# A change to a kernel

A Trainium2 kernel in raw Bass. Each change is traced through the code before it is run; then its result is given, and at the end why.

## The inputs

From the reference program:

~~~python
kernel_name = 'mk_adj_resnorm_d1_adj_64_1c9e1d'
_drawn_inputs = setup_inputs
def setup_inputs(seed: int = 0):
    np.random.seed(seed)
    _w = jnp.asarray
    def _rec_inputs():
        import jax
        import jax.numpy as jnp
        _gk = jax.random.key(seed)
        x = -0.0001071 + 1.001 * jax.random.normal(jax.random.fold_in(_gk, 1), (8, 3000, 64), jnp.float32)
        _w = (1.0 + jnp.arange(3000, dtype=jnp.float32)) ** -0.5
        _w = _w / _w.mean()
        _pij = jnp.clip(0.00133333 * _w[:, None] * _w[None, :], 0.0, 1.0)
        _a = jax.random.uniform(jax.random.fold_in(_gk, 2), (8, 3000, 3000)) < _pij
        _af = _a.astype(jnp.float32)
        adj = _af
        return x, adj
    x, adj = _rec_inputs()
    def _L0_gnn_setup():
        import jax, jax.numpy as jnp
        import numpy as np
        B, N, F = (2, 3000, 64)
        H, OUT, ATT = (4, 16, 16)
        DENSITY = 0.01
        key = jax.random.key(seed)
        ks = jax.random.split(key, 6)
        h = jax.random.normal(ks[0], (B, N, F), dtype=jnp.float32)
        a = (jax.random.uniform(ks[1], (B, N, N)) < DENSITY).astype(jnp.float32)
        glorot = lambda k, shape: jax.random.uniform(k, shape, jnp.float32, -1.0, 1.0) * jnp.sqrt(6.0 / (shape[-2] + shape[-1]))
        kernel = glorot(ks[2], (H, F, OUT))
        attention_kernel = glorot(ks[3], (H, F, ATT))
        attention_kernel_2 = glorot(ks[4], (H, F, ATT))
        bias = jax.random.normal(ks[5], (1, 1, H, OUT), dtype=jnp.float32) * 0.01
        return {'h': h, 'a': a, 'kernel': kernel, 'attention_kernel': attention_kernel, 'attention_kernel_2': attention_kernel_2, 'bias': bias}
    _L0_gnn_all = _L0_gnn_setup()
    _L0_gnn_in = {k: v for k, v in _L0_gnn_all.items() if k in ('kernel', 'attention_kernel', 'attention_kernel_2', 'bias', )}
    del _L0_gnn_all
    return {
        "x": x,
        "adj": adj,
        "L0_gnn_kernel": _L0_gnn_in["kernel"],
        "L0_gnn_attention_kernel": _L0_gnn_in["attention_kernel"],
        "L0_gnn_attention_kernel_2": _L0_gnn_in["attention_kernel_2"],
        "L0_gnn_bias": _L0_gnn_in["bias"],
    }
def setup_inputs(seed=0):
    import zlib
    import numpy as np
    out = dict(_drawn_inputs(seed))
    spreads = {}
    factors = {'L0_gnn_bias': 8.0}
    for name, (base, spread) in spreads.items():
        noise = np.random.default_rng([zlib.crc32(name.encode()), seed]).standard_normal(out[name].shape)
        drawn = base * np.exp(spread * noise) if base else spread * noise
        out[name] = jnp.asarray(drawn.astype(out[name].dtype))
    for name, factor in factors.items():
        out[name] = (out[name] * factor).astype(out[name].dtype)
    return out
~~~

## The kernel

This version passes the check below. Lines that stand in the diff are not repeated here, as marked.

~~~python
import concourse.bass as bass
from concourse import mybir
from contextlib import ExitStack
B, N, F = 8, 3000, 64
HEADS, OUT, ATT = 4, 16, 16
ROWS = 125
TILES = N // ROWS
PAIRS = TILES // 2
ALL_TILES = B * TILES
UNITS = ALL_TILES * HEADS
SPAN = 500
# ... lines 12 to 25 stand in the diff
    ALU, ACT, AX = mybir.AluOpType, mybir.ActivationFunctionType, mybir.AxisListType
# ... lines 27 to 36 stand in the diff
            return ctx.enter_context(nc.sbuf_tensor(name, shape, dt))
        def sem(name):
            return ctx.enter_context(nc.semaphore(name))
        ident = sb("ident", [128, 128])
        stack = sb("stack", [128, VW])
        w_qk = sb("w_qk", [F, 2 * HEADS * ATT])
# ... lines 43 to 58 stand in the diff
        neg_max = sb("neg_max", [ROWS, HEADS])
        shift = sb("shift", [ROWS, HEADS])
        sums = sb("sums", [128, 2, HEADS, ROWS])
        x_in = sb("x_in", [ROWS, 2, F])
        den = sb("den", [ROWS, 2, HEADS])
        attended = sb("attended", [ROWS, 2, F])
        pre = sb("pre", [ROWS, F])
        pre2 = sb("pre2", [ROWS, 2, F])
        bn = sb("bn", [ROWS, 2, 6])
        moments = sb("moments", [ROWS, 2, 2])
        spread = sb("spread", [ROWS, 2, 2])
        y_out = sb("y_out", [ROWS, 2, F])
        bank = [ctx.enter_context(nc.psum_tensor(f"bank{i}", [128, 2 if i < 2 else 1, 512], fp32))
                for i in range(6)]
        scores_ps = [bank[0], bank[1]]
        transposed_ps = [bank[2], bank[3]]
        sums_ps = bank[4]
        final_ps = bank[5]
# ... lines 77 to 83 stand in the diff
        prep_first = sem("prep_first")
        prep_rest = sem("prep_rest")
        prep_second = sem("prep_second")
# ... lines 87 to 93 stand in the diff
        q_loaded = [sem(f"q_loaded{j}") for j in range(2)]
        adj_loaded = [sem(f"adj_loaded{j}") for j in range(2)]
        x_loaded = [sem(f"x_loaded{j}") for j in range(2)]
        out_stored = [sem(f"out_stored{j}") for j in range(2)]
        pen_ready = sem("pen_ready")
        scores_ready = sem("scores_ready")
        masked_ready = sem("masked_ready")
# ... lines 101 to 106 stand in the diff
        weighted_done = sem("weighted_done")
        sums_copied = sem("sums_copied")
        final_ready = sem("final_ready")
        den_step = sem("den_step")
        attended_ready = sem("attended_ready")
        bn_ready = sem("bn_ready")
        moments_ready = sem("moments_ready")
        out_step = sem("out_step")
        block = ctx.enter_context(nc.Block())
        def all_pairs(engine, body):
            body(0, 0, True)
            with engine.Fori(1, PAIRS) as p:
                body(0, p, False)
            with engine.Fori(1, B) as b:
# ... lines 121 to 126 stand in the diff
        @block.sync
        def _(sp):
            sp.dma_start(w_qk[:, 0:64].rearrange("f (h d) -> f h d", h=HEADS),
                         w_self.rearrange("h f d -> f h d")).then_inc(const_loaded, 16)
            sp.dma_start(w_qk[:, 64:128].rearrange("f (h d) -> f h d", h=HEADS),
                         w_other.rearrange("h f d -> f h d")).then_inc(const_loaded, 16)
            sp.dma_start(w_v[:, :].rearrange("f (h d) -> f h d", h=HEADS),
                         w_feat.rearrange("h f d -> f h d")).then_inc(const_loaded, 16)
# ... lines 135 to 172 stand in the diff
                        sp.wait_ge(weighted_done, b * (TILES * HEADS * STEPS) - (HEADS - 1 - h) * STEPS)
# ... lines 174 to 207 stand in the diff
                load_first_pair(b, False)
                load_pairs(b)
        @block.gpsimd
        def _(pool):
            pool.memset(ident[:, :], 0.0).then_inc(const_made, 1)
            pool.memset(minus_half[:, :], -0.5).then_inc(const_made, 1)
            pool.memset(v_prep[:, :, :, :], 0.0).then_inc(const_made, 1)
            pool.wait_ge(const_made, 3)
            pool.memset(v_prep[:, :, :, OUT:OUT + 1], 1.0).then_inc(const_made, 1)
# ... lines 217 to 268 stand in the diff
                        act.wait_ge(prep_v, b * 3)
# ... lines 270 to 355 stand in the diff
                    dve.wait_ge(prep_v, b * 3 + s + 1)
                    dve.tensor_copy(
# ... lines 358 to 398 stand in the diff
                dve.wait_ge(den_step, 2 * i + 1)
                dve.reciprocal(den[:, j, :], den[:, j, :]).then_inc(den_step, 1)
                dve.wait_ge(den_step, 2 * i + 2)
                dve.tensor_tensor(
                    attended[:, j, :].rearrange("p (h o) -> p h o", h=HEADS),
                    final_ps[0:ROWS, 0, 0:HEADS * VW].rearrange("p (h c) -> p h c", h=HEADS)[:, :, 0:OUT],
# ... lines 405 to 411 stand in the diff
            def pair(b, p, first):
                for j in range(2):
# ... lines 414 to 447 stand in the diff
                    for t in range(8):
                        last = pe.matmul(bank[4 + s % 2][0:ROWS, 0, t * 64:(t + 1) * 64],
# ... lines 450 to 458 stand in the diff
            pe.sem_inc(final_ready, 1)
# ... lines 460 to 466 stand in the diff
                    lo = (2 * g + c) * SPAN
                    last = pe.matmul(scores_ps[(h * GROUPS + g) % 2][0:ROWS, c, 0:SPAN],
                                     q_sb[:, j, h, :], k_sb[:, h, lo:lo + SPAN], start=True, stop=True)
# ... lines 470 to 483 stand in the diff
                if s == 0:
                    if b is not None:
                        pe.wait_ge(v_loaded[h], (b + 1) * 16)
                    if not (isinstance(v, int) and v < 1):
                        pe.wait_ge(sums_copied, v)
                pe.wait_ge(copied_ready, n + 1)
                buf = (2 * h + s) % COPIES
                for c in range(BLOCKS):
                    last = pe.matmul(sums_ps[32 * c:32 * c + VW, 0, 0:ROWS], v_sb[:, h, s * BLOCKS + c, :],
                                     probsT[:, buf, c * ROWS:(c + 1) * ROWS],
                                     start=(s == 0), stop=(s == STEPS - 1), tile_position=(0, 32 * c))
                last.then_inc(weighted_done, 1)
# ... lines 496 to 502 stand in the diff
                last.then_inc(final_ready, 1)
            def lagged(v, h, k, b, before):
                transposes(v, h, k)
                if k > 0:
                    weighted(v, h, k - 1, b)
                elif before:
                    weighted(v - 1, (h - 1) % HEADS, STEPS - 1, b)
            def pair(b, p, first):
# ... lines 511 to 530 stand in the diff
            final(ALL_TILES - 1, 1, False)
_INS = ["x", "adj", "L0_gnn_kernel", "L0_gnn_attention_kernel", "L0_gnn_attention_kernel_2", "L0_gnn_bias"]
def kernel(**inputs):
    import numpy as _np
    import concourse.bacc as _bacc
    from concourse import mybir as _mybir
    from concourse.bass_utils import run_bass_kernel_spmd as _run
    nc = _bacc.Bacc("TRN2", target_bir_lowering=False, num_devices=1)
    arrays, args = {}, []
    for name in _INS:
        a = _np.ascontiguousarray(inputs[name])
        arrays[f"in_{name}"] = a
        args.append(nc.dram_tensor(f"in_{name}", a.shape, _mybir.dt.from_np(a.dtype), kind="ExternalInput").ap())
    out = nc.dram_tensor("out_0", (B, N, F), _mybir.dt.from_np(_np.dtype("float32")), kind="ExternalOutput").ap()
    gat_kernel(nc, *args, out)
    r = _run(nc, [arrays], core_ids=[0])
    return r.results[0]["out_0"]
~~~

## The check

Each version is built for the chip and then run in the instruction-level simulator with its race detector on. The run must end, and the outputs must be finite and agree with the reference within bounds. A version can fail by a data race, a semaphore race, a deadlock, NaN or inf, wrong values, a read of memory that it has not written, or a refusal by the build. The simulator fills memory that was never written with NaN and refuses most reads of bytes that still belong to an earlier tile. The race detector takes semaphore waits and drains, with what follows from them, as order. Queue order serves between TensorE's matmuls and transposes, except in the row-tile case below; on another engine it does not order a compute instruction's write after an earlier compute instruction's read, whatever the distance. It also counts as data races, when nothing orders them, two engines on one PSUM bank and 32-partition quadrant, reads included; two matmuls from different row tiles of one tiling mode into one bank and quadrant; and two Pool instructions in which different Q7 cores both read or both write the same 16 partitions, the cores being counted from each operand's start partition. A wait on an engine's compute instruction covers its earlier compute instructions. Most reads of SBUF or PSUM bytes last written under another tensor's name are refused, padding included.

## Change 1, to the kernel above

~~~diff
--- before.py
+++ after.py
@@ -12,14 +12,15 @@
 GROUPS = N // (2 * SPAN)
 BLOCKS = 4
 STEPS = TILES // BLOCKS
-LAG = 2
+LAG = 3
+RELU_COLS = 1000
 COPIES = 4
 PENALTY = 3.0e37
 FLOOR = -1.0e30
 SLOPE = 0.2
 EPS = 1e-5
-K_PART = (0, 1, 2, 0, 1, 2, 0, 1)
-Q_PART = (0, 0, 0, 1, 1, 1, 2, 2)
+Q_PART = (0, 1, 2, 0, 1, 2, 0, 1)
+K_PART = (0, 0, 0, 1, 1, 1, 2, 2)
 VW = 32
 def gat_kernel(nc, x, adj, w_feat, w_self, w_other, bias, out):
     fp32, bf16 = mybir.dt.float32, mybir.dt.bfloat16
@@ -27,10 +28,10 @@
     x_rows = x.rearrange("b n f -> (b n) f")
     adj_rows = adj.rearrange("b n m -> (b n) m")
     out_rows = out.rearrange("b n f -> (b n) f")
-    q_dram = nc.dram_tensor("q_parts", [B, HEADS, 128, N], bf16, kind="Internal").ap()
-    k_dram = nc.dram_tensor("k_parts", [B, HEADS, 128, N], bf16, kind="Internal").ap()
+    qk_dram = nc.dram_tensor("qk_parts", [B, 2, HEADS, 3, ATT, N], bf16, kind="Internal").ap()
     v_dram = nc.dram_tensor("values", [B, HEADS, ROWS, TILES * VW], fp32, kind="Internal").ap()
-    q_parts = q_dram.rearrange("b h p n -> (b h p) n")
+    qk_rows = qk_dram.rearrange("b s h t d n -> (b s h t d) n")
+    HEAD_ROWS = 3 * ATT
     ctx = ExitStack()
     with ctx:
         def sb(name, shape, dt=fp32):
@@ -43,16 +44,17 @@
         w_v = sb("w_v", [F, HEADS * OUT])
         bias_rows = sb("bias_rows", [ROWS, HEADS * OUT])
         minus_half = sb("minus_half", [ROWS, 1])
-        x_all = sb("x_all", [ROWS, TILES, F])
-        xT = sb("xT", [F, N])
-        parts = sb("parts", [128, 3, N], bf16)
-        rest = sb("rest", [128, N])
+        parts = sb("parts", [128, 2, 3, N], bf16)
         v_prep = sb("v_prep", [ROWS, HEADS, TILES, VW])
         k_sb = sb("k_sb", [128, HEADS, N], bf16)
         v_sb = sb("v_sb", [ROWS, HEADS, TILES, VW])
         q_sb = sb("q_sb", [128, 2, HEADS, ROWS], bf16)
         pen = sb("pen", [ROWS, 2, N])
-        probs = sb("probs", [ROWS, HEADS, N])
+        probs = sb("probs", [128, HEADS, N])
+        relu = sb("relu", [ROWS, 2, RELU_COLS])
+        rest = probs[:, 0, :]
+        xT = probs[0:F, 1, :]
+        x_all = [probs[0:ROWS, 2 + c, 0:TILES * F].rearrange("p (t f) -> p t f", t=TILES) for c in range(2)]
         probsT = sb("probsT", [ROWS, COPIES, BLOCKS * ROWS])
         group_max = sb("group_max", [ROWS, HEADS, GROUPS])
         row_max = sb("row_max", [ROWS, HEADS])
@@ -77,7 +79,7 @@
         const_loaded = sem("const_loaded")
         const_made = sem("const_made")
         stack_made = sem("stack_made")
-        x_all_loaded = sem("x_all_loaded")
+        x_all_loaded = [sem(f"x_all_loaded{c}") for c in range(2)]
         prep_xT = sem("prep_xT")
         prep_xT_copied = sem("prep_xT_copied")
         prep_qk = sem("prep_qk")
@@ -87,7 +89,7 @@
         prep_third = sem("prep_third")
         prep_v = sem("prep_v")
         prep_v_copied = sem("prep_v_copied")
-        parts_stored = sem("parts_stored")
+        parts_stored = [sem(f"parts_stored{c}") for c in range(2)]
         values_stored = sem("values_stored")
         k_loaded = [sem(f"k_loaded{h}") for h in range(HEADS)]
         v_loaded = [sem(f"v_loaded{h}") for h in range(HEADS)]
@@ -101,6 +103,8 @@
         dve_small = sem("dve_small")
         shift_ready = sem("shift_ready")
         leaky_ready = sem("leaky_ready")
+        relu_ready = sem("relu_ready")
+        added_ready = sem("added_ready")
         exp_ready = sem("exp_ready")
         transposed_ready = sem("transposed_ready")
         copied_ready = sem("copied_ready")
@@ -121,6 +125,16 @@
                 with engine.Fori(0, PAIRS) as p:
                     body(b, p, False)
         POOL_STEPS = 6
+        OUT_START = 4 * POOL_STEPS
+        ATTENDED_START = 1
+        def all_graphs(engine, body):
+            for c in range(2):
+                body(c, c, c == 0)
+            with engine.Fori(1, B // 2) as q:
+                for c in range(2):
+                    body(2 * q + c, c, False)
+        def group(g):
+            return slice(2 * g * SPAN, 2 * (g + 1) * SPAN)
         def alone(engine, semaphore, value):
             engine.wait_ge(const_made, 5)
             engine.wait_ge(semaphore, value)
@@ -135,38 +149,62 @@
             sp.dma_start(bias_rows[:, :],
                          bias.rearrange("a b h o -> (a b) (h o)").broadcast_to([ROWS, HEADS * OUT])
                          ).then_inc(const_loaded, 16)
-            def project_graph(b, first):
-                if not first:
-                    sp.wait_ge(prep_xT, b * STEPS)
-                sp.dma_start(x_all[:, :, :],
-                             x_rows[bass.ds(b * N, N), :].rearrange("(t p) f -> p t f", p=ROWS)
-                             ).then_inc(x_all_loaded, 16)
-                sp.wait_ge(prep_first, (b + 1) * STEPS)
-                sp.wait_ge(prep_second, (b + 1) * STEPS)
-                sp.wait_ge(prep_third, (b + 1) * STEPS)
-                for g in range(8):
-                    rows = slice(g * ATT, (g + 1) * ATT)
-                    sp.dma_start(q_dram[bass.ds(b, 1), :, rows, :].rearrange("b h d n -> (b h) d n"),
-                                 parts[0:64, Q_PART[g], :]
-                                 ).then_inc(parts_stored, 16)
-                    sp.dma_start(k_dram[bass.ds(b, 1), :, rows, :].rearrange("b h d n -> (b h) d n"),
-                                 parts[64:128, K_PART[g], :]
-                                 ).then_inc(parts_stored, 16)
+            def load_graph(b, c, first):
+                if not (isinstance(b, int) and b < 2):
+                    sp.wait_ge(prep_xT, (b - 1) * STEPS)
+                sp.dma_start(x_all[c], x_rows[bass.ds(b * N, N), :].rearrange("(t p) f -> p t f", p=ROWS)
+                             ).then_inc(x_all_loaded[c], 16)
+            def store_graph(b, c, first):
+                for t, done in ((0, prep_first), (1, prep_second), (2, prep_third)):
+                    sp.wait_ge(done, (b + 1) * STEPS)
+                    for side in range(2):
+                        sp.dma_start(qk_dram.rearrange("b s h t d n -> (b s) h t d n")
+                                     [bass.ds(2 * b + side, 1), :, t, :, :].rearrange("a h d n -> (a h) d n"),
+                                     parts[64 * side:64 * side + 64, c, t, :]).then_inc(parts_stored[c], 16)
                 sp.wait_ge(prep_v_copied, (b + 1) * 3)
                 sp.dma_start(v_dram.rearrange("b h p c -> (b h) p c")[bass.ds(b * HEADS, HEADS), :, :]
                              .rearrange("h p c -> p h c"),
                              v_prep[:, :, :, :].rearrange("p h t c -> p h (t c)")).then_inc(values_stored, 16)
-            project_graph(0, True)
-            with sp.Fori(1, B) as b:
-                project_graph(b, False)
-            sp.wait_ge(parts_stored, B * 8 * 2 * 16)
+            def load_adj(b, p, j, first):
+                i = b * TILES + 2 * p + j
+                if not first:
+                    sp.wait_ge(masked_ready, (i - 1) * (HEADS * GROUPS))
+                for lo, hi in ((0, 112), (112, ROWS)):
+                    sp.dma_start(pen[lo:hi, j, :], adj_rows[bass.ds(i * ROWS + lo, hi - lo), :]
+                                 ).then_inc(adj_loaded[j], 16)
+            load_graph(0, 0, True)
+            load_graph(1, 1, True)
+            for j in range(2):
+                load_adj(0, 0, j, True)
+            store_graph(0, 0, True)
+            load_graph(2, 0, False)
+            store_graph(1, 1, False)
+            load_graph(3, 1, False)
+            with sp.Fori(1, B // 2 - 1) as q:
+                for c in range(2):
+                    store_graph(2 * q + c, c, False)
+                    load_graph(2 * q + c + 2, c, False)
+            for c in range(2):
+                store_graph(B - 2 + c, c, False)
+            for c in range(2):
+                sp.wait_ge(parts_stored[c], B // 2 * 6 * 16)
             sp.wait_ge(values_stored, B * 16)
+            def load_q(b, p, j):
+                for lo, rows in ((0, 3 * ATT), (3 * ATT, 3 * ATT), (6 * ATT, 2 * ATT)):
+                    sp.dma_start(q_sb[lo:lo + rows, j, :, :],
+                                 qk_rows[bass.ds(b * (2 * HEADS * HEAD_ROWS), HEADS * HEAD_ROWS),
+                                         bass.ds((2 * p + j) * ROWS, ROWS)]
+                                 .rearrange("(h r) n -> r h n", h=HEADS)[0:rows, :, :]
+                                 ).then_inc(q_loaded[j], 16)
             def load_k(b, first):
                 for h in range(HEADS):
                     if not first:
                         sp.wait_ge(scores_ready, b * (TILES * HEADS * GROUPS) - (HEADS - 1 - h) * GROUPS)
-                    sp.dma_start(k_sb[:, h, :], k_dram.rearrange("b h p n -> (b h p) n")
-                                 [bass.ds((b * HEADS + h) * 128, 128), :]).then_inc(k_loaded[h], 16)
+                    for g in range(8):
+                        sp.dma_start(k_sb[g * ATT:(g + 1) * ATT, h, :],
+                                     qk_rows[bass.ds(b * (2 * HEADS * HEAD_ROWS)
+                                                     + ((HEADS + h) * 3 + K_PART[g]) * ATT, ATT), :]
+                                     ).then_inc(k_loaded[h], 16)
             def load_v(b, first):
                 for h in range(HEADS):
                     if not first:
@@ -174,34 +212,20 @@
                     sp.dma_start(v_sb[:, h, :, :].rearrange("p t c -> p (t c)"),
                                  v_dram.rearrange("b h p c -> (b h p) c")
                                  [bass.ds((b * HEADS + h) * ROWS, ROWS), :]).then_inc(v_loaded[h], 16)
-            def load_rows(b, p, j, first):
-                i = b * TILES + 2 * p + j
+            def load_first_pair(b, first):
                 if not first:
-                    sp.wait_ge(masked_ready, (i - 1) * (HEADS * GROUPS))
-                for lo, hi in ((0, 112), (112, ROWS)):
-                    sp.dma_start(pen[lo:hi, j, :], adj_rows[bass.ds(i * ROWS + lo, hi - lo), :]
-                                 ).then_inc(adj_loaded[j], 16)
-                sp.dma_start(q_sb[:, j, :, :],
-                             q_parts[bass.ds(b * (HEADS * 128), HEADS * 128), bass.ds(
-                                 (2 * p + j) * ROWS, ROWS)].rearrange("(h p) n -> p h n", p=128)
-                             ).then_inc(q_loaded[j], 16)
-            def load_x(b, p, j, first):
-                i = b * TILES + 2 * p + j
+                    load_adj(b, 0, 0, False)
+                load_q(b, 0, 0)
+                load_k(b, first)
                 if not first:
-                    sp.wait_ge(out_step, (i - 2) * POOL_STEPS + 3)
-                sp.dma_start(x_in[:, j, :], x_rows[bass.ds(i * ROWS, ROWS), :]).then_inc(x_loaded[j], 16)
-            def load_first_pair(b, first):
-                load_rows(b, 0, 0, first)
-                load_k(b, first)
-                load_x(b, 0, 0, first)
-                load_rows(b, 0, 1, first)
+                    load_adj(b, 0, 1, False)
+                load_q(b, 0, 1)
                 load_v(b, first)
-                load_x(b, 0, 1, first)
             def load_pairs(b):
                 with sp.Fori(1, PAIRS) as p:
                     for j in range(2):
-                        load_rows(b, p, j, False)
-                        load_x(b, p, j, False)
+                        load_adj(b, p, j, False)
+                        load_q(b, p, j)
             load_first_pair(0, True)
             load_pairs(0)
             with sp.Fori(1, B) as b:
@@ -217,52 +241,76 @@
             pool.affine_select(out=ident[:, :], in_=ident[:, :], compare_op=ALU.not_equal, fill=1.0,
                                base=0, pattern=[[-1, 128]], channel_multiplier=1).then_inc(const_made, 1)
             pool.wait_ge(const_loaded, 64)
-            def penalty(p, i, j):
-                alone(pool, adj_loaded[j], (p + 1) * 32)
+            pool.sem_inc(out_step, OUT_START)
+            for j in range(2):
+                pool.dma_start(x_in[:, j, :], x_rows[j * ROWS:(j + 1) * ROWS, :]).then_inc(x_loaded[j], 16)
+            def penalty(i, j, rounds):
+                alone(pool, adj_loaded[j], rounds * 32)
                 pool.tensor_scalar(pen[:, j, :], pen[:, j, :], -1.0, PENALTY, ALU.add, ALU.mult
                                    ).then_inc(pen_ready, 1)
-            def finish(p, i, j, first):
-                base = i * POOL_STEPS
-                pool.wait_ge(attended_ready, i + 1)
-                if not first:
-                    pool.wait_ge(out_step, base)
+            def add_relu(v, h):
+                pool.wait_ge(relu_ready, v + 1)
+                pool.tensor_tensor(probs[0:ROWS, h, 0:RELU_COLS], probs[0:ROWS, h, 0:RELU_COLS],
+                                   relu[:, h % 2, :], ALU.add).then_inc(added_ready, 1)
+            def residual(i, j, rounds, more):
+                base = OUT_START + i * POOL_STEPS
+                pool.wait_ge(attended_ready, i + 1 + ATTENDED_START)
+                pool.wait_ge(out_step, base)
                 pool.tensor_tensor(pre[:, :], attended[:, j, :], bias_rows[:, :], ALU.add).then_inc(out_step, 1)
                 alone(pool, out_step, base + 1)
                 pool.tensor_scalar(pre[:, :], pre[:, :], 0.0, None, ALU.max).then_inc(out_step, 1)
                 pool.wait_ge(out_step, base + 2)
-                pool.wait_ge(x_loaded[j], (p + 1) * 16)
+                pool.wait_ge(x_loaded[j], rounds * 16)
                 pool.tensor_tensor(pre2[:, j, :], pre[:, :], x_in[:, j, :], ALU.add).then_inc(out_step, 1)
+                pool.wait_ge(out_step, base + 3)
+                if more:
+                    pool.dma_start(x_in[:, j, :], x_rows[bass.ds((i + 2) * ROWS, ROWS), :]
+                                   ).then_inc(x_loaded[j], 16)
+            def normalised(i, j, rounds, first):
+                base = OUT_START + i * POOL_STEPS
                 alone(pool, moments_ready, i + 1)
                 pool.tensor_scalar(spread[:, j, 0:1], moments[:, j, 1:2], EPS, None, ALU.add
                                    ).then_inc(out_step, 1)
                 pool.wait_ge(out_step, base + 4)
                 pool.tensor_tensor(spread[:, j, 1:2], spread[:, j, 0:1], minus_half[:, :], ALU.pow
                                    ).then_inc(out_step, 1)
-                pool.wait_ge(out_step, base + 5)
+                alone(pool, out_step, base + 5)
                 if not first:
-                    alone(pool, out_stored[j], p * 16)
+                    alone(pool, out_stored[j], (rounds - 1) * 16)
                 pool.tensor_scalar(y_out[:, j, :], pre2[:, j, :], moments[:, j, 0:1], spread[:, j, 1:2],
                                    ALU.subtract, ALU.mult).then_inc(out_step, 1)
                 pool.wait_ge(out_step, base + 6)
                 pool.dma_start(out_rows[bass.ds(i * ROWS, ROWS), :], y_out[:, j, :]
                                ).then_inc(out_stored[j], 16)
-            penalty(0, 0, 0)
-            penalty(0, 1, 1)
-            penalty(1, 2, 0)
-            finish(0, 0, 0, True)
-            penalty(1, 3, 1)
-            finish(0, 1, 1, True)
-            with pool.Fori(2, ALL_TILES // 2) as p:
+            penalty(0, 0, 1)
+            def pair(p, begin, end):
                 for j in range(2):
-                    penalty(p, 2 * p + j, j)
-                    finish(p - 1, 2 * p - 2 + j, j, False)
+                    i = 2 * p + j
+                    for h in range(HEADS):
+                        if not (begin and i == 0 and h == 0):
+                            add_relu(i * HEADS + h - 1, (h - 1) % HEADS)
+                        if h == 0 and not (begin and i < 3):
+                            normalised(i - 3, 1 - j, p - 1 + j, begin and i < 5)
+                        if h == 1 and not (end and j == 1):
+                            penalty(i + 1, 1 - j, p + 1 + j)
+                        if h == 2 and not (begin and i < 2):
+                            residual(i - 2, j, p, True)
+            pair(0, True, False)
+            pair(1, True, False)
+            pair(2, True, False)
+            with pool.Fori(3, ALL_TILES // 2 - 1) as p:
+                pair(p, False, False)
+            pair(ALL_TILES // 2 - 1, False, True)
+            add_relu(UNITS - 1, HEADS - 1)
+            normalised(ALL_TILES - 3, 1, ALL_TILES // 2 - 1, False)
             for j in range(2):
-                finish(ALL_TILES // 2 - 1, ALL_TILES - 2 + j, j, False)
+                residual(ALL_TILES - 2 + j, j, ALL_TILES // 2, False)
+                normalised(ALL_TILES - 2 + j, j, ALL_TILES // 2, False)
             for j in range(2):
                 pool.wait_ge(out_stored[j], ALL_TILES // 2 * 16)
         @block.scalar
         def _(act):
-            def project_graph(b, first):
+            def project_graph(b, c, first):
                 for s in range(STEPS):
                     act.wait_ge(prep_xT, b * STEPS + s + 1)
                     if s == 0 and not first:
@@ -270,86 +318,83 @@
                         act.wait_ge(prep_qk, b * STEPS)
                     act.activation(xT[:, s * SPAN:(s + 1) * SPAN], bank[2 + s % 2][0:F, 0, 0:SPAN],
                                    ACT.Copy).then_inc(prep_xT_copied, 1)
-                if not first:
-                    act.wait_ge(parts_stored, b * (8 * 2 * 16))
-                for s in range(STEPS):
-                    act.wait_ge(prep_qk, b * STEPS + s + 1)
-                    act.activation(parts[:, 0, s * SPAN:(s + 1) * SPAN], bank[s % 2][:, 0, 0:SPAN],
-                                   ACT.Copy).then_inc(prep_first, 1)
-                    act.wait_ge(prep_rest, b * STEPS + s + 1)
-                    act.activation(parts[:, 1, s * SPAN:(s + 1) * SPAN], rest[:, s * SPAN:(s + 1) * SPAN],
-                                   ACT.Copy).then_inc(prep_second, 1)
-            project_graph(0, True)
-            with act.Fori(1, B) as b:
-                project_graph(b, False)
+                if not (isinstance(b, int) and b < 2):
+                    act.wait_ge(parts_stored[c], (b - c) * (3 * 16))
+                for s in range(STEPS + 1):
+                    if s < STEPS:
+                        act.wait_ge(prep_qk, b * STEPS + s + 1)
+                        act.activation(parts[:, c, 0, s * SPAN:(s + 1) * SPAN],
+                                       bank[s % 2][:, (s // 2) % 2, 0:SPAN], ACT.Copy).then_inc(prep_first, 1)
+                    if s > 0:
+                        act.wait_ge(prep_rest, b * STEPS + s)
+                        act.activation(parts[:, c, 1, (s - 1) * SPAN:s * SPAN],
+                                       rest[:, (s - 1) * SPAN:s * SPAN], ACT.Copy).then_inc(prep_second, 1)
+            all_graphs(act, project_graph)
             def copy_step(v, hv, s):
                 n = v * STEPS + s
                 act.wait_ge(transposed_ready, n + 1)
                 if not (isinstance(n, int) and n < COPIES):
                     act.wait_ge(weighted_done, n - COPIES + 1)
-                act.activation(probsT[:, buf(hv, s), :], transposed_ps[s % 2][0:ROWS, 0, 0:BLOCKS * ROWS],
+                act.activation(probsT[:, (2 * hv + s) % COPIES, :],
+                               transposed_ps[s % 2][0:ROWS, 0, 0:BLOCKS * ROWS],
                                ACT.Copy).then_inc(copied_ready, 1)
-            def buf(hv, s):
-                return (2 * hv + s) % COPIES
-            def exps(u, h):
-                act.wait_ge(leaky_ready, u + 1)
-                act.wait_ge(shift_ready, u + 1)
-                act.activation(probs[:, h, :], probs[:, h, :], ACT.Exp, bias=shift[:, h:h + 1],
-                               scale=1.0 / ATT ** 0.5).then_inc(exp_ready, 1)
-            def copy_sums(u, h, i, j, wait):
-                act.wait_ge(weighted_done, (u + 1) * STEPS)
+            def exps(v, h, g):
+                if g == 0:
+                    act.wait_ge(shift_ready, v + 1)
+                    act.wait_ge(leaky_ready, v + 1)
+                    act.wait_ge(added_ready, v + 1)
+                act.activation(probs[0:ROWS, h, group(g)], probs[0:ROWS, h, group(g)], ACT.Exp,
+                               bias=shift[:, h:h + 1], scale=SLOPE / ATT ** 0.5).then_inc(exp_ready, 1)
+            def relus(v, h):
+                act.wait_ge(masked_ready, v * GROUPS + 1)
+                if not (isinstance(v, int) and v < 2):
+                    act.wait_ge(added_ready, v - 1)
+                act.activation(relu[:, h % 2, :], probs[0:ROWS, h, 0:RELU_COLS], ACT.Relu,
+                               scale=1.0 / SLOPE - 1.0).then_inc(relu_ready, 1)
+            def copy_sums(v, h, i, j, wait):
+                act.wait_ge(weighted_done, (v + 1) * STEPS)
                 if wait:
-                    act.wait_ge(final_ready, i)
-                act.activation(sums[:, j, h, :], sums_ps[:, 0, 0:ROWS], ACT.Copy).then_inc(sums_copied, 1)
+                    act.wait_ge(final_ready, i - 1)
+                act.activation(sums[:, 1 - j, h, :], sums_ps[:, 0, 0:ROWS], ACT.Copy).then_inc(sums_copied, 1)
+            def position(u, i, j, h, wait, begin, end):
+                n = u if begin else LAG + 2
+                if n >= 1 and end <= 0:
+                    relus(u - 1, (h - 1) % HEADS)
+                for g in range(GROUPS):
+                    if n >= LAG and end < LAG:
+                        copy_step(u - LAG, (h - LAG) % HEADS, 2 * g)
+                    if g == 0 and n >= LAG + 1:
+                        copy_sums(u - LAG - 1, h, i, j, wait)
+                    if n >= LAG - 1 and end < LAG - 1:
+                        exps(u - LAG + 1, (h - LAG + 1) % HEADS, g)
+                    if n >= LAG and end < LAG:
+                        copy_step(u - LAG, (h - LAG) % HEADS, 2 * g + 1)
             def pair(b, p, first):
                 for j in range(2):
                     i = b * TILES + 2 * p + j
                     for h in range(HEADS):
-                        u = i * HEADS + h
-                        start = first and j == 0
-                        if not (start and h < LAG):
-                            copy_step(u - LAG, (h - LAG) % HEADS, 0)
-                        if not (start and h < LAG + 1):
-                            if h == HEADS - 1:
-                                copy_sums(u - LAG - 1, 0, i, j, not first)
-                            else:
-                                copy_sums(u - LAG - 1, h + 1, i - 1, 1 - j, not first)
-                        if not (start and h < LAG):
-                            copy_step(u - LAG, (h - LAG) % HEADS, 1)
-                        if not (start and h < 1):
-                            exps(u - 1, (h - 1) % HEADS)
-                        if not (start and h < LAG):
-                            for s in range(2, STEPS):
-                                copy_step(u - LAG, (h - LAG) % HEADS, s)
+                        position(i * HEADS + h, i, j, h, not first, first, -1)
             all_pairs(act, pair)
-            last_tile = ALL_TILES - 1
-            copy_step(UNITS - LAG, 2, 0)
-            copy_sums(UNITS - LAG - 1, 1, last_tile, 1, True)
-            copy_step(UNITS - LAG, 2, 1)
-            exps(UNITS - 1, HEADS - 1)
-            for s in range(2, STEPS):
-                copy_step(UNITS - LAG, 2, s)
-            copy_step(UNITS - 1, 3, 0)
-            copy_sums(UNITS - 2, 2, last_tile, 1, True)
-            for s in range(1, STEPS):
-                copy_step(UNITS - 1, 3, s)
-            copy_sums(UNITS - 1, 3, last_tile, 1, True)
+            for n in range(LAG + 1):
+                position(UNITS + n, ALL_TILES, 0, n, True, False, n)
         @block.vector
         def _(dve):
             dve.wait_ge(const_made, 5)
             for g in range(4):
                 dve.tensor_copy(stack[32 * g:32 * g + 32, :], ident[32 * g:32 * g + 32, 32 * g:32 * g + 32]
                                 ).then_inc(stack_made, 1)
-            def project_graph(b, first):
-                for s in range(STEPS):
-                    cols = slice(s * SPAN, (s + 1) * SPAN)
-                    dve.wait_ge(prep_first, b * STEPS + s + 1)
-                    dve.tensor_tensor(rest[:, cols], bank[s % 2][:, 0, 0:SPAN], parts[:, 0, cols],
-                                      ALU.subtract).then_inc(prep_rest, 1)
-                    dve.wait_ge(prep_second, b * STEPS + s + 1)
-                    dve.wait_ge(prep_rest, b * STEPS + s + 1)
-                    dve.tensor_tensor(parts[:, 2, cols], rest[:, cols], parts[:, 1, cols],
-                                      ALU.subtract).then_inc(prep_third, 1)
+            def project_graph(b, c, first):
+                for s in range(STEPS + 1):
+                    if s < STEPS:
+                        cols = slice(s * SPAN, (s + 1) * SPAN)
+                        dve.wait_ge(prep_first, b * STEPS + s + 1)
+                        dve.tensor_tensor(rest[:, cols], bank[s % 2][:, (s // 2) % 2, 0:SPAN],
+                                          parts[:, c, 0, cols], ALU.subtract).then_inc(prep_rest, 1)
+                    if s > 0:
+                        cols = slice((s - 1) * SPAN, s * SPAN)
+                        dve.wait_ge(prep_second, b * STEPS + s)
+                        dve.tensor_tensor(parts[:, c, 2, cols], rest[:, cols], parts[:, c, 1, cols],
+                                          ALU.subtract).then_inc(prep_third, 1)
                 if not first:
                     dve.wait_ge(values_stored, b * 16)
                 for s in range(3):
@@ -358,41 +403,54 @@
                         v_prep[:, :, 8 * s:8 * s + 8, 0:OUT],
                         bank[4 + s % 2][0:ROWS, 0, :].rearrange("p (t h o) -> p h t o", t=8, h=HEADS)
                     ).then_inc(prep_v_copied, 1)
-            project_graph(0, True)
-            with dve.Fori(1, B) as b:
-                project_graph(b, False)
-            def unit(u, i, j, h, start):
+            all_graphs(dve, project_graph)
+            dve.sem_inc(attended_ready, ATTENDED_START)
+            def masked(u, i, j, h, g, start):
+                if g == 0 and h == 0:
+                    dve.wait_ge(pen_ready, i + 1)
                 if not start:
-                    dve.wait_ge(transposed_ready, (u - HEADS + 1) * STEPS)
-                if h == 0:
-                    dve.wait_ge(pen_ready, i + 1)
-                for g in range(GROUPS):
-                    n = u * GROUPS + g
-                    alone(dve, scores_ready, n + 1)
-                    dve.tensor_tensor_reduce(
-                        out=probs[:, h, 2 * g * SPAN:2 * (g + 1) * SPAN].rearrange("p (a c) -> p a c", a=2),
-                        in0=scores_ps[(h * GROUPS + g) % 2][0:ROWS, :, 0:SPAN],
-                        in1=pen[:, j, 2 * g * SPAN:2 * (g + 1) * SPAN].rearrange("p (a c) -> p a c", a=2),
-                        scale=1.0, scalar=FLOOR, op0=ALU.add, op1=ALU.max,
-                        accum_out=group_max[:, h, g:g + 1]).then_inc(masked_ready, 1)
-                dve.wait_ge(masked_ready, (u + 1) * GROUPS)
-                if not start:
-                    dve.wait_ge(exp_ready, u - HEADS + 1)
-                dve.reduce_max(row_max[:, h:h + 1], group_max[:, h, :], AX.X).then_inc(dve_small, 1)
-                dve.scalar_tensor_tensor(out=probs[:, h, :], in0=probs[:, h, :], scalar=SLOPE,
-                                         in1=probs[:, h, :], op0=ALU.mult, op1=ALU.max
-                                         ).then_inc(leaky_ready, 1)
-                dve.wait_ge(dve_small, 2 * u + 1)
+                    dve.wait_ge(transposed_ready, (u - HEADS) * STEPS + 2 * g + 2)
+                alone(dve, scores_ready, u * GROUPS + g + 1)
+                dve.tensor_tensor_reduce(
+                    out=probs[0:ROWS, h, group(g)].rearrange("p (a c) -> p a c", a=2),
+                    in0=scores_ps[(h * GROUPS + g) % 2][0:ROWS, :, 0:SPAN],
+                    in1=pen[:, j, group(g)].rearrange("p (a c) -> p a c", a=2),
+                    scale=1.0, scalar=FLOOR, op0=ALU.add, op1=ALU.max,
+                    accum_out=group_max[:, h, g:g + 1]).then_inc(masked_ready, 1)
+            def leaky(h, lo, hi):
+                return dve.scalar_tensor_tensor(
+                    out=probs[0:ROWS, h, lo:hi], in0=probs[0:ROWS, h, lo:hi], scalar=1.0 / SLOPE,
+                    in1=probs[0:ROWS, h, lo:hi], op0=ALU.mult, op1=ALU.max)
+            def last_leaky(v, h):
+                leaky(h, 2 * (GROUPS - 1) * SPAN, N).then_inc(leaky_ready, 1)
+                dve.wait_ge(dve_small, 2 * v + 1)
                 dve.tensor_scalar(neg_max[:, h:h + 1], row_max[:, h:h + 1], -1.0 / ATT ** 0.5, None,
                                   ALU.mult).then_inc(dve_small, 1)
-                dve.wait_ge(dve_small, 2 * u + 2)
+            def row_shift(v, h, start):
+                dve.wait_ge(dve_small, 2 * v + 2)
+                if not start:
+                    dve.wait_ge(exp_ready, (v - HEADS + 1) * GROUPS)
                 dve.scalar_tensor_tensor(out=shift[:, h:h + 1], in0=neg_max[:, h:h + 1], scalar=SLOPE,
                                          in1=neg_max[:, h:h + 1], op0=ALU.mult, op1=ALU.min
                                          ).then_inc(shift_ready, 1)
+            def unit(u, i, j, h, start):
+                before = not (start and h == 0)
+                v, hv = u - 1, (h - 1) % HEADS
+                masked(u, i, j, h, 0, start)
+                if before:
+                    last_leaky(v, hv)
+                masked(u, i, j, h, 1, start)
+                if before:
+                    row_shift(v, hv, isinstance(v, int) and v < HEADS)
+                masked(u, i, j, h, 2, start)
+                dve.wait_ge(masked_ready, u * GROUPS + 2)
+                leaky(h, RELU_COLS, 2 * (GROUPS - 1) * SPAN)
+                dve.wait_ge(masked_ready, (u + 1) * GROUPS)
+                dve.reduce_max(row_max[:, h:h + 1], group_max[:, h, :], AX.X).then_inc(dve_small, 1)
             def normalise(i, j, first):
                 dve.wait_ge(final_ready, i + 2)
                 if not first:
-                    dve.wait_ge(out_step, (i - 1) * POOL_STEPS + 1)
+                    dve.wait_ge(out_step, OUT_START + (i - 2) * POOL_STEPS + 1)
                 dve.tensor_scalar(den[:, j, :], final_ps[0:ROWS, 0, 0:HEADS * VW]
                                   .rearrange("p (h c) -> p h c", h=HEADS)[:, :, OUT], 1e-30, None, ALU.max
                                   ).then_inc(den_step, 1)
@@ -405,7 +463,7 @@
                     den[:, j, :].unsqueeze(2).broadcast_to([ROWS, HEADS, OUT]), ALU.mult
                 ).then_inc(attended_ready, 1)
             def statistics(i, j):
-                dve.wait_ge(out_step, i * POOL_STEPS + 3)
+                dve.wait_ge(out_step, OUT_START + i * POOL_STEPS + 3)
                 dve.bn_stats(bn[:, j, :], pre2[:, j, :]).then_inc(bn_ready, 1)
                 alone(dve, bn_ready, i + 1)
                 dve.bn_aggr(moments[:, j, :], bn[:, j, :]).then_inc(moments_ready, 1)
@@ -414,34 +472,36 @@
                     i = b * TILES + 2 * p + j
                     for h in range(HEADS):
                         unit(i * HEADS + h, i, j, h, first and j == 0)
-                        if h == 1 and not first:
+                        if h == 0 and not first:
+                            normalise(i - 2, j, False)
+                        if h == HEADS - 1 and not first:
                             statistics(i - 2, j)
-                        if h == HEADS - 1 and not (first and j == 0):
-                            normalise(i - 1, 1 - j, first)
             all_pairs(dve, pair)
-            statistics(ALL_TILES - 2, 0)
-            normalise(ALL_TILES - 1, 1, False)
-            statistics(ALL_TILES - 1, 1)
+            last_leaky(UNITS - 1, HEADS - 1)
+            row_shift(UNITS - 1, HEADS - 1, False)
+            for j in range(2):
+                normalise(ALL_TILES - 2 + j, j, False)
+                statistics(ALL_TILES - 2 + j, j)
         @block.tensor
         def _(pe):
             pe.wait_ge(const_made, 5)
             pe.wait_ge(const_loaded, 64)
-            def project_graph(b, first):
-                alone(pe, x_all_loaded, (b + 1) * 16)
+            def project_graph(b, c, first):
+                alone(pe, x_all_loaded[c], (b - c) * 8 + 16)
                 for s in range(STEPS):
                     if not (first and s < 2):
                         alone(pe, prep_xT_copied, b * STEPS + s - 1)
-                    for c in range(BLOCKS):
-                        last = pe.transpose(bank[2 + s % 2][0:F, 0, c * ROWS:(c + 1) * ROWS],
-                                            x_all[:, s * BLOCKS + c, :], ident[0:ROWS, 0:ROWS])
+                    for t in range(BLOCKS):
+                        last = pe.transpose(bank[2 + s % 2][0:F, 0, t * ROWS:(t + 1) * ROWS],
+                                            x_all[c][:, s * BLOCKS + t, :], ident[0:ROWS, 0:ROWS])
                     last.then_inc(prep_xT, 1)
-                pe.wait_ge(prep_xT_copied, (b + 1) * STEPS)
                 for s in range(STEPS):
-                    if not (first and s < 2):
-                        pe.wait_ge(prep_rest, b * STEPS + s - 1)
-                        pe.wait_ge(prep_first, b * STEPS + s - 1)
-                    pe.matmul(bank[s % 2][:, 0, 0:SPAN], w_qk[:, :], xT[:, s * SPAN:(s + 1) * SPAN],
-                              start=True, stop=True).then_inc(prep_qk, 1)
+                    pe.wait_ge(prep_xT_copied, b * STEPS + s + 1)
+                    if not (first and s < 4):
+                        pe.wait_ge(prep_rest, b * STEPS + s - 3)
+                        pe.wait_ge(prep_first, b * STEPS + s - 3)
+                    pe.matmul(bank[s % 2][:, (s // 2) % 2, 0:SPAN], w_qk[:, :],
+                              xT[:, s * SPAN:(s + 1) * SPAN], start=True, stop=True).then_inc(prep_qk, 1)
                 for s in range(3):
                     if not (first and s < 2):
                         pe.wait_ge(prep_v_copied, b * 3 + s - 1)
@@ -450,9 +510,7 @@
                                          xT[:, (8 * s + t) * ROWS:(8 * s + t + 1) * ROWS], w_v[:, :],
                                          start=True, stop=True)
                     last.then_inc(prep_v, 1)
-            project_graph(0, True)
-            with pe.Fori(1, B) as b:
-                project_graph(b, False)
+            all_graphs(pe, project_graph)
             pe.wait_ge(prep_v_copied, B * 3)
             pe.wait_ge(prep_rest, B * STEPS)
             pe.wait_ge(stack_made, 4)
@@ -460,7 +518,7 @@
             def scores(u, j, h, g, b, start):
                 n = u * GROUPS + g
                 if g == 0:
-                    pe.wait_ge(k_loaded[h], (b + 1) * 16)
+                    pe.wait_ge(k_loaded[h], (b + 1) * (8 * 16))
                 if not (start and n < 2):
                     pe.wait_ge(masked_ready, n - 1)
                 for c in range(2):
@@ -470,14 +528,14 @@
                 last.then_inc(scores_ready, 1)
             def transposes(v, h, s):
                 n = v * STEPS + s
-                if s == 0:
-                    pe.wait_ge(exp_ready, v + 1)
+                if s % 2 == 0:
+                    pe.wait_ge(exp_ready, v * GROUPS + s // 2 + 1)
                 if not (isinstance(n, int) and n < 2):
                     pe.wait_ge(copied_ready, n - 1)
                 for c in range(BLOCKS):
                     m = (s * BLOCKS + c) * ROWS
                     last = pe.transpose(transposed_ps[s % 2][0:ROWS, 0, c * ROWS:(c + 1) * ROWS],
-                                        probs[:, h, m:m + ROWS], ident[0:ROWS, 0:ROWS])
+                                        probs[0:ROWS, h, m:m + ROWS], ident[0:ROWS, 0:ROWS])
                 last.then_inc(transposed_ready, 1)
             def weighted(v, h, s, b):
                 n = v * STEPS + s
@@ -496,7 +554,7 @@
             def final(i, j, first):
                 pe.wait_ge(sums_copied, (i + 1) * HEADS)
                 if not first:
-                    pe.wait_ge(attended_ready, i)
+                    pe.wait_ge(attended_ready, i + ATTENDED_START)
                 for h in range(HEADS):
                     last = pe.matmul(final_ps[0:ROWS, 0, h * VW:(h + 1) * VW], sums[:, j, h, :], stack[:, :],
                                      start=True, stop=True)
@@ -511,20 +569,21 @@
                 for j in range(2):
                     i = b * TILES + 2 * p + j
                     start = first and j == 0
-                    pe.wait_ge(q_loaded[j], (b * PAIRS + p + 1) * 16)
+                    pe.wait_ge(q_loaded[j], (b * PAIRS + p + 1) * (3 * 16))
                     for h in range(HEADS):
                         u = i * HEADS + h
                         for g in range(GROUPS):
                             scores(u, j, h, g, b, start and h == 0)
-                            if h == HEADS - 1 and g == 0 and not start:
-                                final(i - 1, 1 - j, first)
+                            if h == 0 and g == 0 and not first:
+                                final(i - 2, j, False)
                             if start and h < LAG:
                                 continue
                             for k in (2 * g, 2 * g + 1):
                                 lagged(u - LAG, (h - LAG) % HEADS, k, b if h >= LAG or j == 1 else None,
                                        not (start and h == LAG))
             all_pairs(pe, pair)
-            for v in (UNITS - 2, UNITS - 1):
+            final(ALL_TILES - 2, 0, False)
+            for v in range(UNITS - LAG, UNITS):
                 for k in range(STEPS):
                     lagged(v, v % HEADS, k, None, True)
             weighted(UNITS - 1, HEADS - 1, STEPS - 1, None)
~~~

### Trace

Step 1. Hunks in order.
- Constants: `LAG` 2 to 3, new `RELU_COLS`, `Q_PART` and `K_PART` swapped.
- DRAM: `q_dram`/`k_dram` become `qk_dram`, with three parts stored once.
- SBUF: `parts` is doubled, `relu` added, and `rest`, `xT`, `x_all` become views of `probs`.
- Semaphores: `x_all_loaded` and `parts_stored` split by parity; `relu_ready`, `added_ready` new.
- sync: split load/store of graphs, early `load_adj`, `load_q` in three DMAs, `load_k` in eight.
- gpsimd: loads `x_in`, runs `add_relu`, and splits `finish` into `residual` and `normalised`.
- scalar: skewed projection, exps per group, relus.
- vector: skewed projection, leaky per group, later normalise and statistics.
- tensor: projection over two halves of banks 0 and 1, new lag, `final(i - 2)`.

Step 2. Part layout. Does the product list survive the swap? q rows per head are t*16+d, 48 of them. `load_q` places rows 0:48, 0:48, 0:32 at partitions 0, 48, 96, so the parts are 0,1,2,0,1,2,0,1. `load_k` block g reads row b*384+((4+h)*3+K_PART[g])*16, side 1. The pairs are q0k0, q1k0, q2k0, q0k1, q1k1, q2k1, q0k2, q1k2: the old set mirrored. Counts: k 8*16 = 128 per graph, q 48 per tile, both matching PE's waits.

Step 3. Space. `x_all` 6144, `xT` 12000 and `rest` 12000 bytes leave; `parts` adds 18000 and `relu` 8000. Net shrinkage is 4144 bytes per partition.

Step 4. Projection banks. s uses (bank, half) (0,0),(1,0),(0,1),(1,1),(0,0),(1,0). At graph b, s=0 rewrites (0,0), last used by s=4 of graph b-1, yet the wait is `prep_rest, b * STEPS + s - 3`, which covers only old s up to 2. Is this a race? PE first waits `prep_xT_copied, b * STEPS + s + 1`. ACT's copy follows its old s=6 trip, which waited `prep_rest` for all of graph b-1, and its own `prep_first` reads lie earlier. The order exists by that chain. s=4 in the same graph waits for counts b*6+1, correct.

Step 5. `rest` across graphs. DVE writes `rest` in graph b after its own `prep_third` read in b-1, and queue order does not order that. What waits? PE's third `prep_v` of b-1 waits `prep_v_copied` at (b-1)*3+1, a DVE copy behind all those reads. ACT waits `prep_v, b * 3` before graph b, and DVE waits `prep_first`. Closed. DVE's read of `rest` after its own write goes through `prep_second`, where ACT waited `prep_rest`.

Step 6. `parts` and `x_all` reuse. ACT at b=2 waits `parts_stored[0]` 96, six DMAs; stores waited on all three parts, including DVE's reads. The final count 4*96 = 384 equals `B // 2 * 6 * 16`. `load_graph(2)` waits `prep_xT` 6, graph 0's transposes; PE waits (2-0)*8+16 = 32. sync's order 0,1,store0,2,store1,3, then q=1,2, then stores 6,7 covers all eight without a circle.

Step 7. Views into `probs` keep one tensor name. First masked writes to head 0 follow scores, which follow k loads, which follow `parts_stored` and hence `prep_third`; heads 1 to 3 held PE inputs, already consumed before scores on PE.

Step 8. Score pipeline. masked(u,g) waits `transposed_ready` (u-4)*6+2g+2: group g has 1000 columns, eight blocks, two steps. Exact. Group 0 is finished by ACT relu plus Pool add, group 1 by `leaky(h, 1000, 2000)`, group 2 by `last_leaky`. ACT waits `shift_ready`, `leaky_ready`, `added_ready` at g=0, covering all three. `relu` slot h%2 is rewritten after `added_ready` v-1, the add of v-2.

Step 9. Values. max(5x,x) times 0.2 is leaky; x+relu(4x) is the same. A masked score near -3e37 becomes at most -1.5e38 in size, below fp32's limit, and exp yields 0. An empty row has shift 5e28, against -1.5e36: still 0, and `den` is clamped.

Step 10. Small DVE tiles. `dve_small`: reduce(0) 1, neg(0) 2, reduce(1) 3, neg(1) 4; waits 2v+1 and 2v+2 fit. `shift` at v waits `exp_ready` (v-3)*3, through unit v-4. `neg_max` of v is rewritten after `transposed_ready` of unit v-3, beyond the exp that waited for the old shift.

Step 11. Could ACT, PE, DVE and Pool wait in a ring? At u, exps(u-2) needs row_shift(u-2), issued in DVE unit u-1 after group 1, and add(u-2), whose relu ACT issued at u-1. PE's transposes(u-3) need exps issued at u-1. weighted(u-3,0) needs sums of u-4, copied after PE's last step of u-4, issued just before. No ring. At a graph edge load_v for head 3 waits for a weighted step at h=3,k=0, while PE blocks at k=1 only on head 0, already releasable.

Step 12. Sums and final. Tile i-1 is copied into `sums[1-j]`, waiting `final_ready` i-1, meaning final(i-3). final(i-2) waits `sums_copied` (i-1)*4, met at ACT's tile i-1, h=3. `attended_ready` starts at 1: final(0) waits 1, Pool's residual(0) waits 2. The tail copies with i=192 wait 191 = final(189).

Step 13. Pool tail of each tile. residual(i-2) waits 24+(i-2)*6, and normalised(i-3) has supplied its last three at h=0. Its DVE input statistics(i-3) stands at tile i-1, h=3. Rounds: i=3 gives tile 0, round 1; i=4 tile 1, round 1; i=5 tile 2, round 2, waiting `out_stored[0]` 16. `x_in` refill waits base+3; the last refills are tiles 190 and 191. penalty(i+1) uses p+1+j, right for both j. The end runs normalised(189), then 190 and 191 in turn. All Pool operands start at partition 0, so cores keep their own partitions.

Step 14. `q_sb` and `pen` reuse: `load_adj` waits masked through tile i-2 and precedes `load_q`, except in graph 0's first pair, where the slots are fresh. PE operands, ACT Relu with an immediate scale, and Pool on SBUF are legal.

Step 15. No fault survived. The riskiest new access is PE's rewrite of (0,0) at a graph's start, whose written wait is too small; it is closed by `pe.wait_ge(prep_xT_copied, b * STEPS + s + 1)` behind ACT's `prep_rest` wait. The forecast is a pass, with residual doubt about builder checks on the reshaped DMAs.

Verdict before the run: it passes the check (chance of passing: 83 in 100).

### Result

The version passed the check.

## Why change 1 passed

A near version failed with a semaphore race:

~~~text
SemaphoreRace: PE (I-4245) waits for semaphore $125 q_loaded0 >= 16, which can be met by SP (I-244) (incremented it to 16) and also by SP (I-246) (incremented it to 48): on hardware the wait may pass after either.
~~~

From that version to this one:

~~~diff
--- before.py
+++ after.py
@@ -177,5 +177,4 @@
             for j in range(2):
                 load_adj(0, 0, j, True)
-                sp.dma_start(x_in[:, j, :], x_rows[j * ROWS:(j + 1) * ROWS, :]).then_inc(x_loaded[j], 16)
             store_graph(0, 0, True)
             load_graph(2, 0, False)
@@ -244,4 +243,6 @@
             pool.wait_ge(const_loaded, 64)
             pool.sem_inc(out_step, OUT_START)
+            for j in range(2):
+                pool.dma_start(x_in[:, j, :], x_rows[j * ROWS:(j + 1) * ROWS, :]).then_inc(x_loaded[j], 16)
             def penalty(i, j, rounds):
                 alone(pool, adj_loaded[j], rounds * 32)
@@ -518,5 +519,5 @@
                 n = u * GROUPS + g
                 if g == 0:
-                    pe.wait_ge(k_loaded[h], (b + 1) * 16)
+                    pe.wait_ge(k_loaded[h], (b + 1) * (8 * 16))
                 if not (start and n < 2):
                     pe.wait_ge(masked_ready, n - 1)
@@ -569,5 +570,5 @@
                     i = b * TILES + 2 * p + j
                     start = first and j == 0
-                    pe.wait_ge(q_loaded[j], (b * PAIRS + p + 1) * 16)
+                    pe.wait_ge(q_loaded[j], (b * PAIRS + p + 1) * (3 * 16))
                     for h in range(HEADS):
                         u = i * HEADS + h
~~~

The place most open to breakage was the split loads. `load_q` now issues three DMAs on `q_loaded[j]`, 16 each, and `load_k` issues eight on `k_loaded[h]`. Nothing orders those pieces among themselves.

In the near version PE still waited `(b * PAIRS + p + 1) * 16`. The message reports exactly that: the wait for `q_loaded0 >= 16` can be met by SP I-244, which brought it to 16, or by I-246, which brought it to 48. Any one piece could release PE while the other rows of `q_sb` were missing.

This version waits `* (3 * 16)`, and `* (8 * 16)` for `k_loaded[h]`, so only the whole batch meets the wait. The near version's `k_loaded` wait had the same shape; the message does not name it.

Full totals serve only if batches do not mix. `load_adj` waits `masked_ready` through tile i-2 ahead of the next `load_q` on a slot, and `load_k` waits `scores_ready`; both lie behind PE's earlier load wait.

The rule comes from the message. The Trainium skill's DMA page agrees: increments of DMAs in flight on one semaphore mix, so a smaller value does not say which bytes landed. The kernel before the change had one 16-count DMA per wait on `q_loaded[j]` and `k_loaded[h]`, which protected it.

On a chip. No chip run of this version is shown, and a pass in the simulator leaves that open.

The trace in hindsight. The forecast was right. Step 2 decided it: 48 per tile and 8*16 = 128 per graph, "both matching PE's waits", which are the two totals the near version lacked. Step 14 supplied what keeps batches apart, `load_adj` before `load_q`. Step 2 treated the matter as a count and never asked which increments could meet a smaller wait.

Recounted: 4144 bytes saved, `parts_stored` 96 and 384, `final_ready` 191 at `final(189)`.

The pass settles, for the simulator, step 15's doubt about the reshaped DMAs and steps 4 and 5's chains through ACT.

To carry over. When one DMA is split into several on the same semaphore, check that each wait asks for the sum of all pieces and that the next batch's increments are ordered after that wait or after all the increments that it counts.
